# A change to a kernel

A Trainium2 kernel in raw Bass. Each change is traced through the code before it is run; then its result is given, and at the end why.

## The inputs

From the reference program:

~~~python
kernel_name = 'mk_gnn_resnorm_d2_gnn_r16_06e600'
~~~

The reference program's inputs, by name, type and shape:

~~~text
x: float32 [3125, 128]
src: int32 [100000]
dst: int32 [100000]
L0_gnn_W_self1: float32 [128, 128]
L0_gnn_W_neigh1: float32 [128, 128]
L0_gnn_b1: float32 [128]
L0_gnn_W_self2: float32 [128, 128]
L0_gnn_W_neigh2: float32 [128, 128]
L0_gnn_b2: float32 [128]
L1_gnn_W_pre0: float32 [256, 128]
L1_gnn_b_pre0: float32 [128]
L1_gnn_W_post0: float32 [1664, 128]
L1_gnn_b_post0: float32 [128]
L1_gnn_W_lin0: float32 [128, 128]
L1_gnn_b_lin0: float32 [128]
L1_gnn_ln_w0: float32 [128]
L1_gnn_ln_b0: float32 [128]
L1_gnn_W_pre1: float32 [256, 128]
L1_gnn_b_pre1: float32 [128]
L1_gnn_W_post1: float32 [1664, 128]
L1_gnn_b_post1: float32 [128]
L1_gnn_W_lin1: float32 [128, 128]
L1_gnn_b_lin1: float32 [128]
L1_gnn_ln_w1: float32 [128]
L1_gnn_ln_b1: float32 [128]
~~~

## The kernel

This version passes the check below. Parts that the changes do not touch are left out, as marked.

~~~python
import concourse.bass as bass
from concourse import mybir
from contextlib import ExitStack
F32 = mybir.dt.float32
I32 = mybir.dt.int32
BF16 = mybir.dt.bfloat16
F16 = mybir.dt.float16
ALU = mybir.AluOpType
ACT = mybir.ActivationFunctionType
AX = mybir.AxisListType
P = 128
F = 128
# ... lines 13 to 24 left out
NG = 5
GT = NT // NG
# ... lines 27 to 30 left out
assert NB * NT == N and STEPS % (2 * WIN) == 0 and P * STEPS >= E and E % SAMPLE == 0 and NG * GT == NT
# ... lines 32 to 42 left out
assert NB <= SPAN <= P and PER_BLOCK % STEP == 0 and PIECES % 2 == 1 and PIECES == NG + 2
assert STEP * CODES <= 512 and CODES < 256 and CODES % 2 == 0 and len(TURN_BANKS) == COLS
# ... lines 45 to 54 left out
assert WINDOWS % 2 == 0 and MAX_DEGREE <= FIRST / 4
SUM_RUN, EXTREME_RUN = [0, 1, 3, 5], [2, 4]
GROUPS = [range(4 * g, min(4 * g + 4, NT)) for g in range(-(-NT // 4))]
PAIRS = (NT + 1) // 2
NSLOT = len(GROUPS) * PAIRS
SELECT_BANKS = [4, 6]
PART = 5
NPART = NT // PART
RING = 3
def slot_group(s):
    return s // PAIRS
def slot_sources(s):
    i = s % PAIRS
# ... lines 68 to 71 left out
for _s in range(NSLOT):
    for _a in slot_sources(_s):
        FIRST_USE.setdefault(part_of(_s, _a), _s)
        LAST_USE[part_of(_s, _a)] = _s
NPARTS = len(FIRST_USE)
UNIT0, UNIT_SLOTS = 6, NSLOT - 11
UNITS = [[] for _ in range(NSLOT)]
SUM_SLOT = {}
for _u in range(NT * NPART):
    _s = UNIT0 + _u * UNIT_SLOTS // (NT * NPART)
    UNITS[_s].append((_u // NPART, _u % NPART))
    SUM_SLOT[_u // NPART] = _s
FRONT_SLOT = {}
for _b in range(NT):
    FRONT_SLOT[_b] = max(SUM_SLOT[_b] + 1, FRONT_SLOT.get(_b - 1, -3) + 3)
# ... lines 87 to 92 stand in the diff
ITEM_BASE = {d: 1 + NG * sum(ITEMS[c] for c in DENSE[:i]) for i, d in enumerate(DENSE)}
EVAC = {"sage0": 1, "sage1": 1, "pre0": 2, "pre1": 2}
EVAC_BASE = {d: 1 + NG * sum(EVAC[c] for c in DENSE[:i]) for i, d in enumerate(DENSE)}
def first_root(l, g, later):
    return g + NG if l == 0 else 2 * NG + (g * 2 - 1 if later else 0)
def second_root(g):
    return g * 2 + (2 * NG + 2)
W_SAGE, W_PRE, W_LIN, W_POST = [0, 2], [4, 6], [8, 9], [10, 10]
W_BOTH = 23
NW = 26
V_B, V_BPRE, V_BPOST, V_BLIN, V_LNW, V_LNB = [0, 1], [2, 7], [3, 8], [4, 9], [5, 10], [6, 11]
# ... lines 104 to 109 left out
def gnn_kernel(nc, x, src, dst, w_self1, w_neigh1, b1, w_self2, w_neigh2, b2,
# ... lines 111 to 113 left out
    with ctx:
        def sb(name, shape, dt=F32):
            return ctx.enter_context(nc.sbuf_tensor(name, shape, dt))
        def sem(name):
            return ctx.enter_context(nc.semaphore(name))
# ... lines 119 to 132 left out
        C = sb("C", [P, NT, F])
        Y = sb("Y", [P, NT, F])
        MS = sb("MS", [P, 2, NT, F])
        MEAN, STD = MS[:, 0], MS[:, 1]
# ... lines 137 to 140 left out
        S = sb("S", [P, RING * 4 * PART * P], BF16)
# ... lines 142 to 155 left out
        assert o + STEPS // 2 <= 2048
# ... lines 157 to 162 left out
        weights = sb("weights", [P, NW, F])
        vectors = sb("vectors", [P, NV, F])
        ident = sb("ident", [P, P])
# ... lines 166 to 178 left out
        lhs = rowsf[:, 0:2 * GT * P].rearrange("p (a b) -> p a b", a=2)
# ... lines 180 to 196 left out
        assert o <= 2 * WIN * 2 * F
# ... lines 198 to 208 left out
        assert o <= 2 * WIN * F
        hf, cf, yf = (t[:].rearrange("p a b -> p (a b)") for t in (H, C, Y))
# ... lines 211 to 222 left out
        assert WIDE + 1 + 2 * STEPS <= NT * F and 2 * WIDE + STEPS + 8 + GT * F <= NT * F
# ... lines 224 to 229 left out
        assert COLS * WINDOW * REC <= RING * 2 * PART * P and n % 2 == 0
# ... lines 231 to 233 left out
        assert 3 * WIDE <= RING * 2 * PART * P
        pos, same, extra = (big[:, i * WIDE:(i + 1) * WIDE] for i in range(3))
        bits, seen, taken = (big[:].bitcast(I32)[:, i * WIDE:(i + 1) * WIDE] for i in range(3, 6))
        assert 6 * WIDE <= NT * 3 * F and NT == 25
# ... lines 238 to 243 left out
        assert o + COLS * SAMPLE <= 2 * NT * F
        assert COLS * NS % 2 == 0 and NS // 2 >= SAMPLE
# ... lines 246 to 249 left out
        assert COLS * NS // 2 + REC * WT <= NT * F - 2 * NS and NT * PER_BLOCK <= COLS * NS // 2
# ... lines 251 to 257 left out
        assert o + (len(BATCHES[0]) - 2 * in_a) * SAMPLE <= NT * F - 2 * NS
        o = 3 * NS + REC * STEPS + COLS * SAMPLE
        chunks += [msf.bitcast(I32)[:, o + i * SAMPLE:o + (i + 1) * SAMPLE] for i in range(len(BATCHES[1]))]
        assert o + len(BATCHES[1]) * SAMPLE <= 2 * NT * F
# ... lines 262 to 268 left out
        half_up, half_down, last_k, run_first = (tiny[:, i:i + 1] for i in (34, 35, 33, 32))
        at = [cf[:, i * STEPS:(i + 1) * STEPS] for i in range(4)] + \
            [yf[:, i * STEPS:(i + 1) * STEPS] for i in range(4)] + \
            [stdf[:, i * STEPS:(i + 1) * STEPS] for i in range(4)]
        (r_k, r_open, r_rest, r_place, r_count, r_head, r_load) = at[0:7]
        r_kI, r_int0, r_int1, r_bits, r_mask = (t.bitcast(I32) for t in at[7:12])
        r_shift = histf[:, 0:P]
        r_wrap = histf[:, P:2 * P]
        extreme_low = (H, X)
        ps = ctx.enter_context(nc.psum_tensor("ps", [P, 8, 512], F32))
        acc = ps[:, 0:5]
        turn = ps[:, 5:7]
        turnf = turn.rearrange("p a b -> p (a b)")
        turn_u = ps[:, 7]
        consts = sem("consts")
        pool_chain = sem("pool_chain")
        x_in = sem("x_in")
        dst_in = sem("dst_in")
        samples_in = sem("samples_in")
        src_in = sem("src_in")
        weights_in = sem("weights_in")
        post1_in = sem("post1_in")
        padded = sem("padded")
        dve_chain = sem("dve_chain")
        small_mm = sem("small_mm")
        pe_go = sem("pe_go")
        found = sem("found")
        wchunks_in = sem("wchunks_in")
# ... lines 297 to 306 left out
        act_did = sem("act_did")
        table_ready = sem("table_ready")
        table_in = sem("table_in")
        table_done = sem("table_done")
        marked = sem("marked")
        onehots = sem("onehots")
        pool_opened = sem("pool_opened")
        tallied = sem("tallied")
        counted = sem("counted")
        picks_made = sem("picks_made")
        counts_made = sem("counts_made")
# ... lines 318 to 323 stand in the diff
        rest_consts = sem("rest_consts")
        rest_ready = sem("rest_ready")
        rest_out = sem("rest_out")
        rest_in = sem("rest_in")
        rest_ends = sem("rest_ends")
        rest_turned = sem("rest_turned")
        y_parts = sem("y_parts")
        fill_in = sem("fill_in")
        pick_in = [sem(f"pick_in{r}") for r in range(RING)]
        lift_in = sem("lift_in")
        selected = sem("selected")
# ... lines 335 to 342 left out
        class ScanSems:
            def __init__(self, name, partial=True, looped=True):
# ... lines 345 to 353 left out
                self.ext_in = [sem(name + "ext_in")] if looped else [sem(name + f"ext_in{i}") for i in range(NG)]
                self.start = sem(name + "start")
                if looped:
                    self.staged = sem(name + "staged")
                    self.squared = sem(name + "squared")
                if partial:
# ... lines 360 to 367 left out
                    if looped:
                        self.combined = sem(name + "combined")
        main = ScanSems("x_", looped=False)
# ... lines 371 to 392 left out
        x1_ready = sem("x1_ready")
        h_ready = sem("h_ready")
        rows_ready = sem("rows_ready")
        turned = sem("turned")
        copied = sem("copied")
        product = sem("product")
        evac = sem("evac")
        scales_ready = sem("scales_ready")
# ... lines 401 to 413 left out
        def _(sp):
# ... lines 415 to 442 left out
            for w in range(2):
                sp.dma_start(history[0:P, 0:P], ident[:]).then_inc(general.stored[w], 16)
# ... lines 445 to 474 left out
            def main_scan(l):
# ... lines 476 to 478 left out
                for s in range(NSLOT):
                    for n in loads.get(s, ()):
                        load_part(l, n)
                    for i in SCANNED[s]:
# ... lines 483 to 486 left out
                        sp.wait_ge(main.scan_ops, 2 * WIN * (n + 1))
                        sp.dma_start(hist_rest[:, k * WIN * 2 * F:(k + 1) * WIN * 2 * F],
                                     histf[:, w * WIN * 2 * F:(w + 1) * WIN * 2 * F])\
                            .then_inc(main.stored[w], 16)
# ... lines 491 to 510 left out
            for l in range(2):
                if l == 1:
# ... lines 513 to 515 left out
                    sp.dma_start(weights[:, at, :], w_post1[0:F, :]).then_inc(post1_in, 16)
                    for j in range(3):
                        sp.dma_start(weights[:, at + 1 + j:at + 11 + j:3, :],
                                     w_post1[(1 + 4 * j) * F:(5 + 4 * j) * F, :]
                                     .rearrange("(a p) f -> p a f", p=P)).then_inc(post1_in, 16)
                else:
                    sp.wait_ge(rows_ready, 1)
                    fill(l)
                for g in range(NG):
                    sp.wait_ge(rows_ready, NG * l + g + 1)
                    sp.dma_start(by_block(tables[1 + l])[:, g * GT:(g + 1) * GT],
                                 Y[:, g * GT:(g + 1) * GT]).then_inc(table_done, 16)
# ... lines 528 to 535 left out
            for g in range(NG):
                sp.wait_ge(out_ready, g + 1)
                sp.dma_start(out[g * GT * NB:(g + 1) * GT * NB, :].rearrange("(b p) f -> p b f", p=NB),
                             Y[0:NB, g * GT:(g + 1) * GT, :]).then_inc(out_stored, 16)
            sp.wait_ge(out_stored, 16 * NG)
        @block.scalar
        def _(act):
# ... lines 543 to 549 left out
            for w, at in ((w_self1, 0), (w_neigh1, 1), (w_self2, 2), (w_neigh2, 3), (w_lin0, 8), (w_lin1, 9)):
                act.dma_start(weights[:, at, :], w).then_inc(weights_in, 16)
            for l, w in enumerate((w_pre0, w_pre1)):
                act.dma_start(weights[:, W_PRE[l]:W_PRE[l] + 2, :], w.rearrange("(a p) f -> p a f", p=P))\
                    .then_inc(weights_in, 16)
            at = W_POST[0]
            act.dma_start(weights[:, at, :], w_post0[0:F, :]).then_inc(weights_in, 16)
            for j in range(3):
                act.dma_start(weights[:, at + 1 + j:at + 11 + j:3, :],
# ... lines 559 to 568 left out
            def count_up_to(values, n, tiles):
                asked[0] += 1
                act.wait_ge(act_ask, asked[0])
                for b in tiles:
# ... lines 573 to 580 left out
            for tiles in BATCHES:
                count_up_to(lambda b: samples, NS, tiles)
# ... lines 583 to 586 left out
            act.sem_inc(copied, 1)
# ... lines 588 to 594 left out
            def take_sums(k, b, bank, width):
                act.wait_ge(summed, b + (NT * k + 3))
                if width == F:
                    nc.scalar.activation(msf[:, bass.ds(b * F, F)], acc[:, bank, 0:F], ACT.Copy,
                                         scale=RDEG[:, bass.ds(b, 1)]).then_inc(sums_out, 1)
                else:
                    nc.scalar.copy(msf[:, bass.ds(b * F, F)], acc[:, bank, 0:F])
                    nc.scalar.copy(msf[:, bass.ds(b * F + NT * F, F)], acc[:, bank, F:2 * F])\
# ... lines 603 to 616 left out
            def make_block(b, slot, first=False):
                act.wait_ge(summed, b + 1)
                act.wait_ge(a_stored[slot], (b - slot) * 16 + 16)
                for j in range(PIECES):
                    act.wait_ge(tallied, b * PIECES + (j + 3))
                    nc.scalar.activation(A[:, slot, :, j * STEP * SLICE:(j + 1) * STEP * SLICE],
                                         acc[:, (slot + j) % 2, 0:STEP * CODES].rearrange("p (d a) -> p a d", a=NT),
# ... lines 624 to 631 left out
            def sums(k, width):
                act.wait_ge(parts_ready, k + 1)
# ... lines 634 to 641 left out
                take_sums(k, NT - 2, 1, width)
                take_sums(k, NT - 1, 0, width)
            def root(group):
                act.wait_ge(root_ask, group + 1)
                nc.scalar.activation(M2[:, 0:GT], M1[:, 0:GT], ACT.Sqrt).then_inc(root_did, 1)
            def lhs_copies(d, g):
                n = ITEMS[d]
                for q in range(n):
                    act.wait_ge(turned, g * n + (ITEM_BASE[d] + q))
                    act.wait_ge(product, g * n + (ITEM_BASE[d] + max(q - 1, 0)))
                    nc.scalar.copy(lhs[:, q % 2, :], turnf[:, 0:GT * P]).then_inc(copied, 1)
# ... lines 653 to 658 stand in the diff
                        act.wait_ge(z.landed[w], it * (16 * WIN) + 16 * WIN * (NIT * g + 1))
                        act.wait_ge(z.scan_ops, it * (4 * WIN) + (SCAN0 + 2 * WIN * (2 * NIT * r + w - 1)))
                        nc.scalar.activation(squares[:, w].rearrange("p s f -> p (s f)"),
                                             rows[:, w].rearrange("p s f -> p (s f)"), ACT.Square)\
                            .then_inc(z.squared, 1)
            def tile(t, b):
                return t.rearrange("p a f -> p (a f)")[:, bass.ds(b * F, F)]
            def operands_of(z, l, b):
                act.wait_ge(z.part_turned, b + (NT * l + 1))
                rdeg = RDEG[:, bass.ds(b, 1)]
                nc.scalar.activation(operands[:, 0], tile(MEAN, b), ACT.Copy, scale=rdeg)
                nc.scalar.activation(operands[:, 2], tile(MEAN, b), ACT.Square, scale=rdeg)
                nc.scalar.activation(operands[:, 1], tile(C[:], b), ACT.Copy, scale=HAS[:, bass.ds(b, 1)])
                nc.scalar.copy(operands[:, 3], tile((X, H)[l][:], b)).then_inc(z.means, 1)
# ... lines 673 to 675 left out
            def turned_of(z, l, b):
                act.wait_ge(z.part_turned, b + (NT * l + 2))
                act.wait_ge(z.part_product, b + (NT * l + 1))
                nc.scalar.copy(operandsT.rearrange("p q f -> p (q f)"), acc[:, 3, :])\
                    .then_inc(z.part_copied, 1)
            def general_sums(g):
                with act.If(flagged(act)):
                    squares_of(general, g, SUM_RUN[g])
                    if g > 1:
                        act.wait_ge(general.sums_in, g - 1)
                        if g == 2:
                            act.sem_inc(general.part_copied, 1)
                        with act.Fori(0, NT) as b:
                            operands_of(general, g - 2, b)
                            deviation_of(general, g - 2, b)
# ... lines 691 to 697 stand in the diff
                    if s in AT_FRONT:
                        deviation_of(main, l, AT_FRONT[s])
                    if s - 1 in AT_FRONT:
                        turned_of(main, l, AT_FRONT[s - 1])
                    for b, q in UNITS[s]:
                        if q == NPART - 1:
                            take_sums(k, b, b % 2, 2 * F)
                            if b + 2 < NT:
                                load_block(b + 2, b % 2)
                    if s + 1 in AT_FRONT:
                        act.wait_ge(sums_out, AT_FRONT[s + 1] + (NT * k + 3))
                        operands_of(main, l, AT_FRONT[s + 1])
            def post(l):
                def copy_u(b, t):
                    act.wait_ge(lin_turned, b + (NT * l + 1))
                    act.wait_ge(lin_product, b + (NT * l - 1 + PRE))
                    nc.scalar.copy(lhs_u[:, SLOT[t % GT], :], turn_u[:, 0:P]).then_inc(lin_copied, 1)
                def normalise(g, first, last):
                    act.wait_ge(scales_ready, g + (NG * l + 1))
                    for t in range(first, last + 1):
                        y = tile(Y[:], g * GT + t)
# ... lines 719 to 759 left out
            take_sums(0, NT - 1, 2, F)
            for w in range(2):
                act.wait_ge(a_stored[w], 16 * (1 + 2 * ((NT + 1 - w) // 2)))
            act.sem_inc(main.part_copied, 1)
            general_sums(0)
            dense("sage0")
            sums(1, F)
            general_sums(1)
            lhs_copies("sage1", 0)
            with act.Fori(1, NG) as g:
                lhs_copies("sage1", g)
# ... lines 771 to 777 stand in the diff
        @block.gpsimd
        def _(pool):
            nc.gpsimd.memset(ident[:], 0.0).then_inc(pool_chain, 1)
            nc.gpsimd.memset(shift, 0.0).then_inc(pool_chain, 1)
            nc.gpsimd.memset(wrap, 0.0).then_inc(pool_chain, 1)
            nc.gpsimd.memset(limit[:], FIRST / 2 - 0.5).then_inc(pool_chain, 1)
            nc.gpsimd.memset(ones[:], 1.0).then_inc(consts, 1)
            nc.gpsimd.iota(sliceI, pattern=[[P, COLS]], base=0, channel_multiplier=1).then_inc(consts, 1)
            nc.gpsimd.iota(nodeI, pattern=[[NB, NT]], base=0, channel_multiplier=1).then_inc(consts, 1)
            nc.gpsimd.iota(kposI, pattern=[[1, STEPS]], base=0, channel_multiplier=0).then_inc(consts, 1)
            nc.gpsimd.iota(jcodeI, pattern=[[1, CODES]], base=0, channel_multiplier=0).then_inc(consts, 1)
# ... lines 789 to 792 left out
            nc.gpsimd.affine_select(out=ident[:], in_=ident[:], compare_op=ALU.not_equal, fill=1.0,
# ... lines 794 to 857 left out
            def gather_rest(l):
                pool.wait_ge(main.start, l + 1)
                for k in range(WINDOWS):
                    n, w = l * WINDOWS + k, k % 2
                    for s in range(WIN):
                        if n > 1:
                            pool.wait_ge(main.scan_ops, 2 * ((n - 2) * WIN + s + 1))
                        nc.gpsimd.indirect_dma_start(
                            out=rows[:, w, s, :], out_offset=None, in_=tables[1 + l],
                            in_offset=bass.IndirectOffsetOnAxis(ap=rest_idx[:, k * WIN + s:k * WIN + s + 1], axis=0))\
                            .then_inc(main.landed[w], 16)
                finish_scan(main, l, 16 * (WINDOWS // 2) * (l + 1), rest_history, P * REST, fixI[:, 1:2], restI)
# ... lines 870 to 898 left out
        def _(pe):
            pe.sem_inc(product, 1)
# ... lines 901 to 906 left out
            nc.tensor.matmul(acc[:, 0, 0:NS], ones[0:1, :], sampF, start=True, stop=True).then_inc(small_mm, 1)
            def add_block(k, b, bank, slot, width, a0, a1):
                if a0 == 0:
                    pe.wait_ge(sums_out, b + (NT * k + 1))
                for a in range(a0, a1):
                    for c in range(3):
                        m = nc.tensor.matmul(acc[:, bank, 0:width], A[0:NB, slot, a, :], XS[0:NB, a, c, 0:width],
# ... lines 914 to 916 left out
            def turn_windows(i):
                banks, half = TURN_BANKS[i]
                pe.wait_ge(aligned_in[i], 16)
                for c in range(REC):
                    for t in range(WT):
                        o = (half * WT + t) * P
                        m = nc.tensor.transpose(ps[:, banks[c], o:o + P],
                                                aligned[:, i].rearrange("p (n k) -> p k n", k=WT * REC)[:, t * REC + c],
                                                ident[:])
                m.then_inc(aligned_turned, 1)
            def make_block(b, slot, first=False):
                for j in range(PIECES):
# ... lines 929 to 931 left out
                    for t in range(PT):
                        at = t // WT * CODES
                        m = nc.tensor.matmul(acc[:, h, at:at + CODES], hot_s[:, h, :, t],
# ... lines 935 to 952 left out
            pe.wait_ge(parts_ready, 1)
# ... lines 954 to 959 left out
            nc.tensor.matmul(acc[:, 3, 0:P], tiny[:, 4:5].to_broadcast([P, P]), ident[:],
                             start=True, stop=True).then_inc(small_mm, 1)
            pe.wait_ge(weights_in, 16 * 24)
            def sums(k, width):
                pe.wait_ge(parts_ready, k + 1)
# ... lines 965 to 971 left out
            def carries(z, g, scanned_all):
                pe.wait_ge(z.scan_ops, scanned_all)
                for h in range(2):
                    t = nc.tensor.transpose(turn[:, h, 0:P], hist[:, 1, WIN - 1, h * F:(h + 1) * F], ident[:])
                t.then_inc(z.tail_turned, 1)
                pe.wait_ge(z.carry, g + 1)
                for h in range(2):
                    t = nc.tensor.transpose(turn[:, h, P:2 * P], cin[:, h, 0:P], ident[:])
                t.then_inc(z.carry_turned, 1)
            def turn_operands(z, l, b):
                pe.wait_ge(z.rooted, b + (NT * l + 1))
                pe.wait_ge(z.part_copied, b + (NT * l + 1))
                for q in range(4):
                    m = nc.tensor.transpose(acc[:, 3, q * P:(q + 1) * P], operands[:, q], ident[:])
                m.then_inc(z.part_turned, 1)
            def use_operands(z, l, b):
# ... lines 988 to 990 left out
                for i, (q, at) in enumerate(((0, w + 1), (1, W_BOTH), (2, w + 10))):
                    nc.tensor.matmul(acc[:, 2, 0:3 * F], operandsT[:, q],
                                     weights[:, at:at + 3, :].rearrange("p a f -> p (a f)"),
                                     start=i == 0, stop=False)
                nc.tensor.matmul(acc[:, 2, 0:F], operandsT[:, 3], weights[:, w, :], start=False, stop=True)\
                    .then_inc(z.part_product, 1)
            def select(l, s):
                n = l * NSLOT + s
                bank, blocks = SELECT_BANKS[n % 2], GROUPS[slot_group(s)]
                if n > 1:
# ... lines 1001 to 1006 stand in the diff
                        m = nc.tensor.matmul(ps[:, bank + h, 0:len(blocks) * NB], XS[0:NB + 1, a, c, 0:F],
                                             pick[0:NB + 1, part % RING, 0:len(blocks), a % PART, 0:NB],
                                             start=c == 0, stop=c == 2)
                m.then_inc(selected, 1)
            def lift_absent(l, s):
                n = l * NSLOT + s
                bank, blocks = SELECT_BANKS[n % 2], GROUPS[slot_group(s)]
                pe.wait_ge(topped, n + 1)
                for h, a in enumerate(slot_sources(s)):
                    part = l * NPARTS + part_of(s, a)
                    m = nc.tensor.matmul(ps[:, bank + h, 0:len(blocks) * NB], lift[:],
                                         pick[:, part % RING, 0:len(blocks), a % PART, 0:NB],
                                         start=False, stop=True, skip_group_check=True)
                m.then_inc(lifted, 1)
            def main_scan(l):
                k = 2 + l
                if l == 0:
                    pe.sem_inc(main.part_turned, 1)
                    pe.sem_inc(main.part_product, 1)
# ... lines 1026 to 1036 stand in the diff
                select(l, 0)
                for s in range(NSLOT):
                    if s + 1 < NSLOT:
                        select(l, s + 1)
                    for b, q in UNITS[s][:1]:
                        unit(b, q)
                    lift_absent(l, s)
                    for b, q in UNITS[s][1:]:
                        unit(b, q)
                    if s - 1 in AT_FRONT:
                        turn_operands(main, l, AT_FRONT[s - 1])
                    if s - 2 in AT_FRONT:
                        use_operands(main, l, AT_FRONT[s - 2])
            def post(l):
                w = W_POST[l]
                bt = NT * l
                def turn_ext(b):
                    if b % GT == 0:
                        pe.wait_ge(main.ext_in[b // GT], 16 * GT * (l + 1))
                    if b > 1:
                        pe.wait_ge(merged, bt + b - 1)
                    for h in range(2):
                        m = nc.tensor.transpose(turn[:, b % 2, h * P:(h + 1) * P],
                                                EXT[:, b, h * F:(h + 1) * F], ident[:])
                    m.then_inc(ext_turned, 1)
                turn_ext(0)
                for b in range(NT + LAG):
                    if b + 1 < NT:
                        turn_ext(b + 1)
                    if b < NT:
                        pe.wait_ge(merged, bt + b + 1)
                        pe.wait_ge(lin_out, bt + b - GT + 1 + PRE)
                        for h in range(2):
                            m = nc.tensor.matmul(acc[:, b % GT, 0:3 * F],
                                                 lhs_ext[:, SLOT[b % GT], h * P:(h + 1) * P],
                                                 weights[:, w + 4 + 3 * h:w + 7 + 3 * h, :]
# ... lines 1073 to 1075 left out
                    if j >= 0:
                        nc.tensor.matmul(acc[:, j % GT, 3 * F:4 * F], ones[0:1, :],
                                         vectors[0:1, V_BLIN[l], :], start=True, stop=False)
                        pe.wait_ge(lin_copied, bt + j + 1 + PRE)
                        nc.tensor.matmul(acc[:, j % GT, 3 * F:4 * F], lhs_u[:, SLOT[j % GT], :],
                                         weights[:, W_LIN[l], :], start=False, stop=True).then_inc(lin_product, 1)
                    j = b - LAG + 1
                    if 0 <= j < NT:
                        pe.wait_ge(u_ready, bt + j + 1)
                        pe.wait_ge(lin_copied, bt + j + PRE)
                        nc.tensor.transpose(turn_u[:, 0:P], STD[:, j, :], ident[:])\
                            .then_inc(lin_turned, 1)
            def general_sums(g):
                with pe.If(flagged(pe)):
                    if g > 1:
                        carries(general, EXTREME_RUN[g - 2], SCAN0 + 4 * WIN * NIT * (EXTREME_RUN[g - 2] + 1))
                    carries(general, SUM_RUN[g], SCAN0 + 4 * WIN * NIT * (SUM_RUN[g] + 1))
                    if g == 2:
                        pe.sem_inc(general.part_turned, 1)
                        pe.sem_inc(general.part_product, 1)
                    if g > 1:
# ... lines 1097 to 1102 stand in the diff
                    pe.wait_ge(dense_in, k + 1)
                for g in range(NG):
                    for q in range(n):
                        pe.wait_ge(copied, g * n + (ITEM_BASE[d] + q))
                        if gate is not None:
                            pe.wait_ge(gate, g + 1)
                        for t in range(GT):
                            m = nc.tensor.transpose(turnf[:, t * P:(t + 1) * P],
                                                    sources[q][:, (g * GT + t) * F:(g * GT + t + 1) * F], ident[:])
                        m.then_inc(turned, 1)
                        pe.wait_ge(copied, g * n + (ITEM_BASE[d] + q + 1))
                        if q == 0:
                            pe.wait_ge(evac, g * EVAC[d] + EVAC_BASE[d])
                        c0, c1, first, final = at[q]
                        for t in range(GT):
                            m = nc.tensor.matmul(acc[:, t, c0:c1], lhs[:, q % 2, t * P:(t + 1) * P],
                                                 weights[:, rhs[q]:rhs[q] + (c1 - c0) // F, :]
                                                 .rearrange("p a f -> p (a f)"), start=first, stop=final)
                        m.then_inc(product, 1)
            flat = lambda t: t.rearrange("p a f -> p (a f)")
            general_sums(0)
            dense(0, "sage0", [flat(X[:]), flat(MEAN)], [W_SAGE[0], W_SAGE[0] + 1],
                  [(0, F, True, False), (0, F, False, True)])
            sums(1, F)
            pe.wait_ge(rest_consts, 3)
            pe.wait_ge(rest_ends, 1)
            nc.tensor.matmul(turn_u[:, 0:NT], r_shift, M2, start=True, stop=False)
            nc.tensor.matmul(turn_u[:, 1:NT], r_wrap, M2[:, 0:NT - 1], start=False, stop=True)\
                .then_inc(rest_turned, 1)
            general_sums(1)
# ... lines 1133 to 1140 stand in the diff
                general_sums(2 + l)
                post(l)
        @block.vector
        def _(dve):
            v = nc.vector
            chain = [0]
            link_sem = [dve_chain]
            general_links = [0]
            def link(ins):
                chain[0] += 1
                ins.then_inc(link_sem[0], 1)
# ... lines 1152 to 1154 left out
            def over_n(i, n=NT):
                return vectors[:, i, :].unsqueeze(1).to_broadcast([P, n, F])
# ... lines 1157 to 1162 left out
            dve.sem_inc(evac, 1)
# ... lines 1164 to 1195 left out
            link(v.tensor_copy(samples, acc[:, 0, 0:NS]))
# ... lines 1197 to 1277 left out
            def mark_runs():
# ... lines 1279 to 1298 left out
                link(v.tensor_copy(runm[:, 0, :], acc[:, 3, 0:P]))
# ... lines 1300 to 1305 left out
            def take_windows(i):
# ... lines 1307 to 1310 left out
                got = [ps[:, bank, o:o + WT * P].rearrange("p (t s) -> p t s", t=WT)[:, :, 0:n] for bank in banks]
# ... lines 1312 to 1341 left out
            dve.sem_inc(parts_ready, 1)
# ... lines 1343 to 1400 left out
            def tiles(t, g):
                return t.rearrange("p a f -> p (a f)")[:, bass.ds(g * (GT * F), GT * F)]\
                    .rearrange("p (a f) -> p a f", f=F)
# ... lines 1404 to 1410 left out
            def combine(u, bank, b, add, step):
                step(v.tensor_tensor(u, acc[:, bank, 0:F], add, ALU.add))
                step(v.scalar_tensor_tensor(u, acc[:, bank, F:2 * F], AMP[:, bass.ds(b, 1)], u,
                                            ALU.mult, ALU.add))
                step(v.scalar_tensor_tensor(u, acc[:, bank, 2 * F:3 * F], ATT[:, bass.ds(b, 1)], u,
                                            ALU.mult, ALU.add))
            def take_apart(t, rest, g, at):
                t, rest = t[0:NB], rest[0:NB]
                p0, p1, p2 = (XS.rearrange("p a c f -> p (a c f)")[0:NB, bass.ds(g * (GT * 6 * F), GT * 6 * F)]
                              .rearrange("p (a c f) -> p a c f", c=3, f=2 * F)[:, :, c, at:at + F]
                              for c in range(3))
                link(v.tensor_copy(p0, t))
                link(v.tensor_tensor(rest, t, p0, ALU.subtract))
                link(v.tensor_copy(p1, rest))
                link(v.tensor_tensor(p2, rest, p1, ALU.subtract))
            def square_parts(g):
# ... lines 1427 to 1432 stand in the diff
                def step(ins):
                    n[0] += 1
                    ins.then_inc(z.combined, 1)
                    dve.wait_ge(z.combined, b * 3 + (NT * 3 * l + n[0]))
                combine(tile(STD, b), 2, b, vectors[:, V_BPOST[l], :], link if z is main else step)
                dve.sem_inc(z.partial, 1)
            def open_scan(z, looped=True):
                link(v.memset(hist[:, 1, WIN - 1, :], 0.0))
                if looped:
                    for w in range(2):
                        link(v.tensor_copy(stage[:, w, :], idx[:, w * WIN:(w + 1) * WIN]))
                    dve.sem_inc(z.staged, 2)
                dve.sem_inc(z.start, 1)
# ... lines 1446 to 1485 left out
            def general_sums(g):
# ... lines 1487 to 1489 left out
                with dve.If(flagged(dve)):
                    if g > 1:
                        for i in range(NG):
                            dve.wait_ge(main.ext_in[i], 16 * GT * (g - 1))
                        dve.sem_inc(reload_ask, 1)
                        dve.wait_ge(reloaded, 32 * (g - 1))
                        open_scan(general)
# ... lines 1497 to 1500 left out
                        link(v.memset(Y[:], -BIG))
# ... lines 1502 to 1507 left out
                    open_scan(general)
                    scan(SUM_RUN[g], g, SUM)
                    dve.wait_ge(general.ext_in[0], 16 * NT * (SUM_RUN[g] + 1))
                    link(v.tensor_copy(MEAN, EXT[:, :, 0:F]))
                    link(v.tensor_copy(STD, EXT[:, :, F:2 * F]))
                    if g < 2:
                        link(v.tensor_tensor(MEAN, MEAN, over_f(RDEG), ALU.mult))
# ... lines 1515 to 1526 left out
            def evacuate(d, step):
                n, m = ITEMS[d], EVAC[d]
                if d == "sage0":
                    dve.sem_inc(dense_in, 1)
                for g in range(NG):
                    dve.wait_ge(product, g * n + (ITEM_BASE[d] + n))
                    step(g)
                dve.wait_ge(evac, EVAC_BASE[d] + NG * m)
# ... lines 1535 to 1615 left out
            def hidden(g):
                h = tiles(H[:], g)
                link(v.tensor_tensor(h, acc[:, :, 0:F], over_n(V_B[0], GT), ALU.add))
                dve.sem_inc(evac, 1)
                link(v.tensor_scalar(h, h, 0.0, None, ALU.max))
                take_apart(h, tiles(Y[:], g), g, 0)
            evacuate("sage0", hidden)
            dve.sem_inc(parts_ready, 1)
# ... lines 1624 to 1626 left out
            def result(g, mark, need, first=False):
                dve.wait_ge(product, g * ITEMS["sage1"] + (ITEM_BASE["sage1"] + ITEMS["sage1"]))
                y = tiles(Y[:], g)
                mark(v.tensor_tensor(y, acc[:, :, 0:F], over_n(V_B[1], GT), ALU.add))
                need()
                dve.sem_inc(evac, 1)
                if not first:
                    scaled(g - 1, mark, need)
                mark(v.tensor_tensor(staged[:, 1], y, tiles(X[:], g), ALU.add))
# ... lines 1636 to 1638 left out
            def scaled(g, mark, need):
                normalise(tiles(X[:], g), 1, g, mark, need)
                dve.sem_inc(x1_ready, 1)
# ... lines 1642 to 1645 left out
            def take_top(l, s):
                n = l * NSLOT + s
                g, i = slot_group(s), s % PAIRS
# ... lines 1649 to 1651 left out
                if i == 0:
                    v.tensor_copy(top[:, :, 0:cols], ps[:, bank:bank + 2, 0:cols]).then_inc(topped, 1)
                elif i < PAIRS - 1:
                    dve.wait_ge(topped, n)
                    v.tensor_tensor(top[:, :, 0:cols], top[:, :, 0:cols], ps[:, bank:bank + 2, 0:cols], ALU.max)\
                        .then_inc(topped, 1)
                else:
                    dve.wait_ge(topped, n)
                    v.tensor_tensor(top[:, 0, 0:cols], top[:, 0, 0:cols], ps[:, bank, 0:cols], ALU.max)\
                        .then_inc(topped, 1)
            def take_low(l, s):
                n = l * NSLOT + s
                g, i = slot_group(s), s % PAIRS
# ... lines 1665 to 1667 left out
                if i == 0:
                    v.tensor_copy(low[:, :, 0:cols], ps[:, bank:bank + 2, 0:cols]).then_inc(lowered, 1)
                elif i < PAIRS - 1:
                    dve.wait_ge(lowered, n)
                    v.tensor_tensor(low[:, :, 0:cols], low[:, :, 0:cols], ps[:, bank:bank + 2, 0:cols], ALU.min)\
                        .then_inc(lowered, 1)
                else:
                    dve.wait_ge(lowered, n)
                    v.tensor_tensor(low[:, 0, 0:cols], low[:, 0, 0:cols], ps[:, bank, 0:cols], ALU.min)\
# ... lines 1677 to 1684 left out
                    for t, both, op in ((Y, top, ALU.max), (extreme_low[l], low, ALU.min)):
# ... lines 1686 to 1688 left out
            def scan_row(l, i):
                k, s = i // WIN, i % WIN
                n, w = l * WINDOWS + k, k % 2
                if s == 0:
                    dve.wait_ge(main.landed[w], 16 * WIN * (n // 2 + 1))
                    if n > 1:
                        dve.wait_ge(main.stored[w], 16 * (n // 2))
                done = 2 * (n * WIN + s) - 1
                last = hist[:, w, s - 1, :] if s else hist[:, 1 - w, WIN - 1, :]
                col = rest_neg[:, i:i + 1]
                if done > 0:
                    dve.wait_ge(main.scan_ops, done)
                v.scalar_tensor_tensor(hist[:, w, s, 0:F], last[:, 0:F], col, rows[:, w, s, :],
                                       ALU.add, ALU.max).then_inc(main.scan_ops, 1)
                if done > 0:
                    dve.wait_ge(main.scan_ops, done + 1)
# ... lines 1705 to 1711 stand in the diff
                    link(v.tensor_tensor(X[:], X[:], H[:], ALU.add))
                    dve.sem_inc(xh_ready, 1)
                    dve.wait_ge(post1_in, 16 * 4)
                both = weights[:, W_BOTH:W_BOTH + 3]
                link(v.tensor_tensor(both, weights[:, W_POST[l] + 4:W_POST[l] + 7],
                                     weights[:, W_POST[l] + 7:W_POST[l] + 10], ALU.add))
                for s in range(NSLOT):
                    take_top(l, s)
                    half = len(SCANNED[s]) // 2
                    for i in SCANNED[s][:half]:
                        scan_row(l, i)
                    take_low(l, s)
                    if s - 3 in AT_FRONT:
# ... lines 1725 to 1734 stand in the diff
            def post(l):
                bt = NT * l
                def merge(b, t, mark, need):
                    dve.wait_ge(ext_turned, bt + b + 1)
                    dve.wait_ge(ext_product, bt + b - 1 + PRE)
                    mark(v.tensor_tensor(lhs_ext[:, SLOT[t], 0:P], turn[:, b % 2, 0:P], Y[:, b, :], ALU.max))
                    v.tensor_tensor(lhs_ext[:, SLOT[t], P:2 * P], turn[:, b % 2, P:2 * P], extreme_low[l][:, b, :],
                                    ALU.min).then_inc(merged, 1)
                def tile_step(b, t, j, mark, need):
                    if b is not None:
                        u = tile(STD, b)
                        dve.wait_ge(ext_product, b + (bt + 1 + PRE))
                        u1 = mark(v.tensor_tensor(u, acc[:, t, 0:F], u, ALU.add))
                    if j is not None:
                        bank = (t - OUT_LAG) % GT
                        dve.wait_ge(lin_product, j + (bt + 1 + PRE))
                        mark(v.tensor_copy(tile(Y[:], j), acc[:, bank, 3 * F:4 * F]))
                    if b is not None:
                        need(u1)
                        u2 = mark(v.scalar_tensor_tensor(u, acc[:, t, F:2 * F], AMP[:, bass.ds(b, 1)], u,
                                                         ALU.mult, ALU.add))
                    if j is not None:
                        z2 = mark(v.bn_stats(bn[:, bank, :], acc[:, bank, 3 * F:4 * F]))
                    if b is not None:
                        need(u2)
                        v.scalar_tensor_tensor(u, acc[:, t, 2 * F:3 * F], ATT[:, bass.ds(b, 1)], u,
# ... lines 1761 to 1769 left out
                def scale_group(asked, mark, need):
# ... lines 1771 to 1775 left out
                    dve.sem_inc(scales_ready, 1)
                def weight(g0, mark, need):
                    dve.wait_ge(normed, g0 * GT + (NT * l + GT))
                    y = tiles(Y[:], g0)
                    mark(v.tensor_tensor(y, y, over_n(V_LNW[l], GT), ALU.mult))
                    need()
                def bias(g0, mark, need):
                    y = tiles(Y[:], g0)
                    mark(v.tensor_tensor(y, y, over_n(V_LNB[l], GT), ALU.add))
                    need()
                def residual(g0, mark, need):
                    y = tiles(Y[:], g0)
                    if l == 0:
                        mark(v.scalar_tensor_tensor(tiles(H[:], g0), y, 0.0, tiles(X[:], g0), ALU.max, ALU.add))
                        need()
                        dve.sem_inc(h_ready, 1)
                    else:
                        if g0 == 0:
                            dve.wait_ge(xh_in, 16)
                        mark(v.tensor_tensor(staged[:, 1], y, tiles(H[:], g0), ALU.add))
# ... lines 1796 to 1798 left out
                def result(g0, asked, mark, need):
                    normalise(tiles(Y[:], g0), 1, asked, mark, need)
# ... lines 1801 to 1819 left out
                            result(g - 2, second_root(g - 2), mark, need)
                for g in range(NG + 1):
                    if g == 0:
                        merge(0, 0, mark, need)
                    group(g, mark, need, g > 0, g > 1, tiles_left=g < NG)
                weight(NG - 1, mark, need)
                bias(NG - 1, mark, need)
                residual(NG - 1, mark, need)
                if l == 1:
                    result(NG - 1, second_root(NG - 1) - 1, mark, need)
            dve.sem_inc(main.partial, 1)
# ... lines 1831 to 1844 stand in the diff
                    dve.sem_inc(h_free, 1)
                post(l)
_INS = ['x', 'src', 'dst', 'L0_gnn_W_self1', 'L0_gnn_W_neigh1', 'L0_gnn_b1', 'L0_gnn_W_self2', 'L0_gnn_W_neigh2',
        'L0_gnn_b2', 'L1_gnn_W_pre0', 'L1_gnn_b_pre0', 'L1_gnn_W_post0', 'L1_gnn_b_post0', 'L1_gnn_W_lin0',
        'L1_gnn_b_lin0', 'L1_gnn_ln_w0', 'L1_gnn_ln_b0', 'L1_gnn_W_pre1', 'L1_gnn_b_pre1', 'L1_gnn_W_post1',
        'L1_gnn_b_post1', 'L1_gnn_W_lin1', 'L1_gnn_b_lin1', 'L1_gnn_ln_w1', 'L1_gnn_ln_b1']
def kernel(**inputs):
    import numpy as np
    import concourse.bacc as bacc
    from concourse.bass_utils import run_bass_kernel_spmd
    nc = bacc.Bacc("TRN2", target_bir_lowering=False, num_devices=1)
# ... lines 1856 to 1863 left out
~~~

## The check

Each version is built for the chip and then run in the instruction-level simulator with its race detector on. The run must end, and the outputs must be finite and agree with the reference within bounds. A version can fail by a data race, a semaphore race, a deadlock, NaN or inf, wrong values, a read of memory that it has not written, or a refusal by the build. The simulator fills memory that was never written with NaN and refuses most reads of bytes that still belong to an earlier tile.

## Change 1, to the kernel above

~~~diff
--- before.py
+++ after.py
@@ -87,6 +87,12 @@
 assert FRONT_SLOT[NT - 1] + 3 < NSLOT
 AT_FRONT = {s: b for b, s in FRONT_SLOT.items()}
 SCANNED = [range(s * REST // NSLOT, (s + 1) * REST // NSLOT) for s in range(NSLOT)]
+SPLIT_SLOT = {1: 2, 3: 3, 5: 4}
+SQUARE_SLOT = {0: 0, 2: 1, 4: 2, 6: 3, 7: 4}
+for _s, _g in SPLIT_SLOT.items():
+    assert _s + 2 <= _g * GT // 2
+for _s, _g in SQUARE_SLOT.items():
+    assert (0, _g) not in [u for _t in range(_s + 1) for u in UNITS[_t]]
 SUM, EXTREME = 0, 1
 DENSE = ["sage0", "sage1", "pre0", "pre1"]
 ITEMS = {"sage0": 2, "sage1": 2, "pre0": 1, "pre1": 1}
@@ -318,6 +324,7 @@
         a_stored = [sem("a_stored0"), sem("a_stored1")]
         a_in = [sem("a_in0"), sem("a_in1")]
         parts_ready = sem("parts_ready")
+        squares_ready = sem("squares_ready")
         summed = sem("summed")
         sums_out = sem("sums_out")
         rest_open = sem("rest_open")
@@ -653,6 +660,11 @@
             def dense(d):
                 with act.Fori(0, NG) as g:
                     lhs_copies(d, g)
+            def dense_pre(d):
+                for g in range(NG):
+                    act.wait_ge(turned, ITEM_BASE[d] + g)
+                    act.wait_ge(product, ITEM_BASE[d] + max(g - 1, 0))
+                    nc.scalar.copy(lhs[:, g % 2, :], turnf[:, 0:GT * P]).then_inc(copied, 1)
             def squares_of(z, g, r):
                 with act.Fori(0, NIT) as it:
                     for w in range(2):
@@ -691,7 +703,7 @@
                             turned_of(general, g - 2, b)
             def main_scan(l):
                 k = 2 + l
-                act.wait_ge(y_parts, l + 1)
+                act.wait_ge(y_parts, NG * l + 1)
                 load_block(0, 0)
                 load_block(1, 1)
                 for s in range(NSLOT):
@@ -771,7 +783,7 @@
                 root(g - 1)
             root(NG - 1)
             for l in range(2):
-                dense(f"pre{l}")
+                dense_pre(f"pre{l}")
                 main_scan(l)
                 general_sums(2 + l)
                 post(l)
@@ -1001,6 +1013,8 @@
                     pe.wait_ge(lowered, n - 1)
                 for h, a in enumerate(slot_sources(s)):
                     part = l * NPARTS + part_of(s, a)
+                    if a % GT == 0 and s < PAIRS:
+                        pe.wait_ge(y_parts, NG * l + a // GT + 1)
                     if a % PART == 0:
                         pe.wait_ge(pick_in[part % RING], 16 * (part // RING + 1))
                     for c in range(3):
@@ -1026,11 +1040,10 @@
                     pe.wait_ge(lift_in, 16)
                 else:
                     pe.wait_ge(post1_in, 16 * 4)
-                pe.wait_ge(y_parts, l + 1)
                 pe.wait_ge(fill_in, 48 * (l + 1))
                 def unit(b, q):
-                    if b == 0 and q == 0:
-                        pe.wait_ge(parts_ready, k + 1)
+                    if b == 0:
+                        pe.wait_ge(squares_ready, NG * l + q + 1)
                     if q == 0:
                         pe.wait_ge(a_in[b % 2], 16 * (b // 2 + 1 + (k - 1) * ((NT + 1 - b % 2) // 2)))
                     add_block(k, b, b % 2, b % 2, 2 * F, q * PART, (q + 1) * PART)
@@ -1097,6 +1110,26 @@
                         with pe.Fori(0, NT) as b:
                             turn_operands(general, g - 2, b)
                             use_operands(general, g - 2, b)
+            def dense_pre(l, d, source, gate):
+                def turn_group(g):
+                    pe.wait_ge(copied, ITEM_BASE[d] + g)
+                    pe.wait_ge(gate, g + 1)
+                    for t in range(GT):
+                        m = nc.tensor.transpose(turnf[:, t * P:(t + 1) * P],
+                                                source[:, (g * GT + t) * F:(g * GT + t + 1) * F], ident[:])
+                    m.then_inc(turned, 1)
+                turn_group(0)
+                for g in range(NG):
+                    if g + 1 < NG:
+                        turn_group(g + 1)
+                    pe.wait_ge(copied, ITEM_BASE[d] + g + 1)
+                    pe.wait_ge(evac, EVAC_BASE[d] + max(g - 1, 0) * EVAC[d])
+                    o = g % 2 * 2 * F
+                    for t in range(GT):
+                        m = nc.tensor.matmul(acc[:, t, o:o + 2 * F], lhs[:, g % 2, t * P:(t + 1) * P],
+                                             weights[:, W_PRE[l]:W_PRE[l] + 2, :].rearrange("p a f -> p (a f)"),
+                                             start=True, stop=True)
+                    m.then_inc(product, 1)
             def dense(k, d, sources, rhs, at, gate=None):
                 n = ITEMS[d]
                 if gate is None:
@@ -1133,8 +1166,7 @@
             dense(1, "sage1", [flat(H[:]), flat(MEAN)], [W_SAGE[1], W_SAGE[1] + 1],
                   [(0, F, True, False), (0, F, False, True)])
             for l, inp in ((0, X), (1, H)):
-                dense(2 + l, f"pre{l}", [flat(inp[:])], [W_PRE[l]], [(0, 2 * F, True, True)],
-                      (x1_ready, h_ready)[l])
+                dense_pre(l, f"pre{l}", flat(inp[:]), (x1_ready, h_ready)[l])
                 main_scan(l)
                 pe.wait_ge(lowered, NSLOT * (l + 1))
                 carries(main, l, 2 * WIN * WINDOWS * (l + 1))
@@ -1427,6 +1459,9 @@
                 t = tiles(Y[:], g)
                 link(v.tensor_tensor(tiles(STD, g), t, t, ALU.mult))
                 take_apart(tiles(STD, g), tiles(MEAN, g), g, F)
+            def split_rows(g):
+                take_apart(tiles(Y[:], g), tiles(MEAN, g), g, 0)
+                dve.sem_inc(y_parts, 1)
             def back(z, l, b):
                 dve.wait_ge(z.part_product, b + (NT * l + 2))
                 n = [0]
@@ -1705,7 +1740,6 @@
                 v.scalar_tensor_tensor(hist[:, w, s, F:2 * F], last[:, F:2 * F], col, rows[:, w, s, :],
                                        ALU.subtract, ALU.min).then_inc(main.scan_ops, 1)
             def main_scan(l):
-                open_scan(main, looped=False)
                 if l == 0:
                     dve.wait_ge(saved, 32)
                 else:
@@ -1725,10 +1759,11 @@
                         back(main, l, AT_FRONT[s - 3])
                     if s in AT_FRONT:
                         front(main, l, AT_FRONT[s])
-                    if s < NG:
-                        square_parts(s)
-                        if s == NG - 1:
-                            dve.sem_inc(parts_ready, 1)
+                    if s in SPLIT_SLOT:
+                        split_rows(SPLIT_SLOT[s])
+                    if s in SQUARE_SLOT:
+                        square_parts(SQUARE_SLOT[s])
+                        dve.sem_inc(squares_ready, 1)
                     for i in SCANNED[s][half:]:
                         scan_row(l, i)
                 carry(main, l, EXTREME, ALU.add, ALU.max, ALU.min)
@@ -1831,14 +1866,15 @@
             for l, inp in ((0, X), (1, H)):
                 d = f"pre{l}"
                 def split(g):
-                    v.tensor_tensor(tiles(C[:], g), acc[:, :, 0:F], over_n(V_BPRE[l], GT), ALU.add)\
-                        .then_inc(evac, 1)
-                    v.tensor_copy(tiles(Y[:], g), acc[:, :, F:2 * F]).then_inc(evac, 1)
-                    dve.wait_ge(evac, g * EVAC[d] + (EVAC_BASE[d] + EVAC[d]))
-                    dve.sem_inc(rows_ready, 1)
-                    take_apart(tiles(Y[:], g), tiles(MEAN, g), g, 0)
+                    o = g % 2 * 2 * F
+                    v.tensor_copy(tiles(Y[:], g), acc[:, :, o + F:o + 2 * F]).then_inc(rows_ready, 1)
+                    v.tensor_tensor(tiles(C[:], g), acc[:, :, o:o + F], over_n(V_BPRE[l], GT), ALU.add)\
+                        .then_inc(evac, EVAC[d])
                 evacuate(d, split)
-                dve.sem_inc(y_parts, 1)
+                dve.wait_ge(rows_ready, NG * (l + 1))
+                open_scan(main, looped=False)
+                split_rows(0)
+                split_rows(1)
                 main_scan(l)
                 general_sums(2 + l)
                 if l == 1:
~~~

### Trace

1. The hunks in order.
- Tables: `SPLIT_SLOT = {1: 2, 3: 3, 5: 4}`, `SQUARE_SLOT = {0: 0, 2: 1, 4: 2, 6: 3, 7: 4}`, plus asserts.
- New semaphore `squares_ready`.
- ACT `dense_pre`: fills `lhs[:, g % 2]` from `turnf` (banks 5, 6); uses `turned`, `product`, `copied`.
- ACT `main_scan`: `y_parts` threshold becomes `NG * l + 1`.
- ACT calls `dense_pre`.
- PE `select`: waits on `y_parts` per source group.
- PE `main_scan`: the `y_parts` wait is removed, and `unit` waits on `squares_ready` for b == 0.
- PE `dense_pre`: transposes one group ahead; the matmul goes to `acc[:, t, o:o + 2 * F]` with `o = g % 2 * 2 * F` (banks 0 to 4).
- PE calls `dense_pre`.
- DVE `split_rows`: XS columns 0:F, MEAN scratch, `y_parts`.
- DVE `main_scan` loses `open_scan`; splits and squares go into slots.
- DVE `split`: reads the `o` half, Y copy increments `rows_ready`, C add increments `evac` by 2; then `open_scan`, `split_rows(0)`, `split_rows(1)`.

2. Asserts. NT = 25, NG = GT = PART = NPART = 5, 7 groups, PAIRS = 13, NSLOT = 91, UNIT_SLOTS = 80. Units for b = 0 sit at 6 + u*80//125: slots 6, 6, 7, 7, 8. Split asserts: 3 <= 5, 5 <= 7, 7 <= 10. Square asserts: slot 6 against (0,3) in slot 7, slot 7 against (0,4) in slot 8. All hold.

3. Can `squares_ready` deadlock or be late? DVE increments it at the ends of slots 0, 2, 4, 6, 7, five per layer. PE unit (0,0) in slot 6 needs 1. Unit (0,3) in slot 7 needs 4, supplied in DVE slot 6, whose latest need from PE is `lifted` for slot 6, already issued. Unit (0,4) is issued in PE slot 8 and needs 5 from DVE slot 7, which needs the lift of slot 7, earlier on PE. Layer 1 needs 6 to 10. Closed, no cycle.

4. Is XS read before it is split? The printed slot layout implies pairs of sources; the body of `slot_sources` is partly left out, but the assert `_s + 2 <= _g * GT // 2` fits a = 2i, 2i+1. Sources 0, 5, 10, 15, 20 come in slots 0, 2, 5, 7, 10. The wait `pe.wait_ge(y_parts, NG * l + a // GT + 1)` asks for 1, 2, 3, 4, 5. `select(l, 5)` is issued in PE slot 4 and needs the split from DVE slot 1; `select(l, 10)` in slot 9 needs the split from slot 5. Per layer `y_parts` rises by 2 + 3 = 5, so layer 1 starts at 5 and first asks 6. Closed.

5. Does MEAN/STD scratch meet ACT's `take_sums`? ACT writes tile 0 only after unit (0,4), which waits for all five squares. The last scratch writes are in slot 7, before `squares_ready` reaches 5. Y is first overwritten by the extremes when `i == PAIRS - 1`, slot 12, after the last square in slot 7. Closed.

6. `open_scan` and `rows`. `lhs` is `rowsf[:, 0:2 * GT * P]`, and the gather writes `rows` once `main.start` rises. `evacuate` has waited for `product` of g = 4 by then, so PE no longer reads `lhs`. Closed by `dve.wait_ge(product, g * n + (ITEM_BASE[d] + n))`. The wait of the gather for `table_done` is in lines left out and is not altered.

7. Counts of `dense_pre`. ITEM_BASE: pre0 = 21, pre1 = 26. EVAC_BASE: pre0 = 11, pre1 = 21. Before pre0: `turned` 20, `copied` 21, `product` 21, `evac` 11.
- g = 0: PE transposes at `copied` 21; ACT copies at `turned` 21, `product` 21; `copied` becomes 22.
- g = 1: transposes wait for `copied` 22, so `turnf` has been read; ACT writes `lhs` half 1 at `turned` 22.
- g = 2: ACT waits for `product` 22, the matmuls that read half 0.
- g = 4: ACT waits for `turned` 25 and `product` 24.
PE's transpose of g + 1 waits only for the copy of g and for `gate`, which DVE raises before it evacuates this phase, so there is no cycle. Closed.

8. Do the accumulator bytes race? PE waits `evac` at `EVAC_BASE[d] + max(g - 1, 0) * EVAC[d]`: 11, 11, 13, 15, 17. g = 2 rewrites columns 0:256 after 13, when `split(0)` has finished its C add. The Y copy precedes that add on DVE; the Trainium skill gives VectorE's queue as strict FIFO. Columns do not overlap between halves, and 2*256 = 512 fits the bank. `start=True` clears only bits, and each group is a single matmul per region. By bytes this holds.

9. Do the banks race? Both halves are in the same banks: `acc = ps[:, 0:5]`, and bank t holds columns 0:256 for even g and 256:512 for odd g. The Trainium skill's page on PSUM says that a TensorE write and a VectorE read of one bank × quadrant at the same time collide even at disjoint columns, with an error and wrong reads, so ordering must be by bank.
Trace pre0. DVE reaches `evacuate` only after all `x1_ready` work. By then PE can have done g = 0 and g = 1 (both need only `evac` 11), so `product` can be 23, and PE holds at g = 2 for `evac` 13. `split(0)` ends, `evac` = 13, and PE starts g = 2 into columns 0:256 of banks 0 to 4. DVE at once enters `split(1)`, whose wait `product` 23 is met, and runs `v.tensor_copy(tiles(Y[:], g), acc[:, :, o + F:o + 2 * F])`, reading columns 384:512 of banks 0 to 4. Nothing orders the two: g = 2 does not wait for `evac` 15, and `split(1)` does not wait for `product` 24. The same holds for g = 3 beside `split(2)`, and in pre1.

10. Could timing keep them apart? Each DVE op covers 5 * 128 = 640 elements from PSUM, about 0.67 µs or more, two ops per group, over all five banks. PE's `lhs` for g = 2 needs `product` 22 and `turned` 23, both long met. Both engines are released by the same event, so overlap is nearly sure. The old `dense` waited for `evac` at `g * EVAC[d] + EVAC_BASE[d]`, all groups evacuated, before each write. Other printed pipelines alternate by bank: `turn[:, b % 2]`, `SELECT_BANKS`, `acc[:, bank]` with b % 2. So this access is new in kind.

11. Pre1 start: `evac` 21 is already met, so could g = 1 overwrite columns 384:512 of `post(0)` before they are read? Its `lhs` comes from ACT after `normalise`, which waits `scales_ready` for the last group, following the `bn_stats` reads. Closed.

12. Weighing. Slots, counts and XS parts are consistent, with no deadlock or stale data. The one fault is the half-bank double buffering: PE writes banks 0 to 4 while DVE reads them, unordered, first met in pre0 around g = 2. The forecast is a PSUM bank conflict reported as a race; the remaining doubt is whether the detector judges by bank or only by bytes.

Verdict before the run: it fails with a data race (chance of passing: 24 in 100).

### Result

The version failed with a data race.

~~~text
PsumBankConflict: PSUM bank conflict (core 0): DVE READ(ps) and the earlier PE WRITE(ps) both use PSUM bank 0, partitions 0-31, and nothing orders them: the earlier instruction is PE instruction #5059 and engine DVE is only synchronized with PE instructions through #5053.
Prior Instruction I-8115 :  PE Matmult wait:S[evac]>=11 out=[dt.float32@ps_set+256:[[4096, 128], [1, 256]]] in=[dt.float32@weights_set+512:[[3328, 128], [1, 256]], dt.float32@scanned_set+640:[[5376, 128], [1, 128]]] start_tensor_calc=True stop_tensor_calc=True tile_size=(128, 128) tile_position=(0, 0) 
Current Instruction I-17569 : DVE TensorCopy wait:S[product]>=22 out=[dt.float32@Y_set:[[3200, 128], [1, 640]]] in=[dt.float32@ps_set+128:[[4096, 128], [512, 5], [1, 128]]]  update:S[rows_ready]++1
  F
~~~

## Trying a fix

Step 9 found it, one group later than reported: the PE Matmult behind `evac` >= 11 writes `ps` from column 256 (g = 1), while `split(0)`, behind `product` >= 22, reads from column 128, both in bank 0. Each write must wait for the previous group's evacuation.

~~~diff
--- before.py
+++ after.py
@@ -1124,5 +1124,5 @@
                         turn_group(g + 1)
                     pe.wait_ge(copied, ITEM_BASE[d] + g + 1)
-                    pe.wait_ge(evac, EVAC_BASE[d] + max(g - 1, 0) * EVAC[d])
+                    pe.wait_ge(evac, EVAC_BASE[d] + g * EVAC[d])
                     o = g % 2 * 2 * F
                     for t in range(GT):
~~~

The matmuls now wait for `evac` 11, 13, 15, 17, 19 in pre0 and 21 to 29 in pre1. Each value comes from the C add of the previous group, which needs only products already issued, so no cycle arises. Transposes still run one group ahead in banks 5 and 6. The risk is a second fault in the moved splits, squares or `open_scan`, hidden because the run stopped in pre0; their counts were closed in the trace. Chance of passing: 83 in 100.

The patched version passed the check.

The passing run confirms that the new `evac` threshold orders each group's matmuls behind the previous group's reads; the patched version was not run on a chip. It cures the fault and keeps the transposes one group ahead, but gives up overlapping matmuls with the previous evacuation, so the halves chosen by `o` no longer serve a purpose. The forecast says "Each value comes from the C add of the previous group": 11 comes from the last sage1 `result`.

## Why change 1 failed

The deciding rule is in the Trainium skill's PSUM page: order by bank × quadrant, not by address. Before the change, `pe.wait_ge(evac, g * EVAC[d] + EVAC_BASE[d])` held each group's matmuls until the previous group was evacuated. By that page overlapping accesses on a chip raise `PSUM_COLLISION` and can corrupt the read, so harm is possible; the failing version was not run on one.

The trace in hindsight. The forecast was right, and step 9 decided it. Step 12 is false in "first met in pre0 around g = 2": the reported pair is the group 1 write against the group 0 read. Step 9 found the g = 2 pair, also unordered, but passed over this earlier one. Step 3 is false in "at the ends of slots 0, 2, 4, 6, 7": `dve.sem_inc(squares_ready, 1)` stands before the second half of the slot's `scan_row` calls, which does not change its conclusion. The result settles the doubt whether the detector judges by bank. The bases 21 and 11 recompute correctly, and the pass of the patched version showed no fault in the moved splits and squares. Step 4 used the left-out body of `slot_sources`, step 6 left the gather's table wait open, and step 11 relied on left-out calls of `normalise`.

To carry over. When a change double-buffers PSUM by column halves, list the banks that the producer of the next group and the reader of the current one touch, and check their waits from the first pair onward; two engines on disjoint columns of one bank and quadrant still need an order.
